# A change to a kernel

A Trainium2 kernel in raw Bass. Each change is traced through the code before it is run; then its result is given, and at the end why.

## The inputs

From the reference program:

~~~python
kernel_name = 'mk_decoder_preln_d1_seqx_r8_440bf5'
~~~

The reference program's inputs, by name, type and shape:

~~~text
x: float32 [32, 64, 512]
ctx_1024: float32 [32, 64, 128]
L0_attn_Wq_d: float32 [512, 12]
L0_attn_bq_d: float32 [12]
L0_attn_W_qk: float32 [12, 128]
L0_attn_b_qk: float32 [128]
L0_attn_Wkv_d: float32 [512, 4]
L0_attn_bkv_d: float32 [4]
L0_attn_Wv_u: float32 [4, 512]
L0_attn_bv_u: float32 [512]
L0_attn_Wo: float32 [512, 512]
L0_attn_bo: float32 [512]
L0_xattn_Wq: float32 [64, 64]
L0_xattn_Wk: float32 [64, 64]
L0_xattn_Wv: float32 [64, 64]
L0_xattn_Wskip: float32 [64, 64]
L0_ffn_lora_A: float32 [8, 16, 512]
L0_ffn_lora_B: float32 [8, 512, 16]
L0_ffn_W: float32 [512, 512]
L0_ffn_bias: float32 [512]
L0_ffn_lora_weights: float32 [8]
~~~

## The kernel

This version passes the check below. Parts that the changes do not touch are left out, as marked.

~~~python
from contextlib import ExitStack
import concourse.bass as bass
from concourse import mybir
F32 = mybir.dt.float32
BF16 = mybir.dt.bfloat16
ALU = mybir.AluOpType
ACT = mybir.ActivationFunctionType
AX_X = mybir.AxisListType.X
P = 128
B, S, D = 32, 64, 512
PAIRS = B * S // P
DC = D // P
H, LAT, QL = 32, 4, 12
HP = H // 2
HD = D // H
CD, CM = S, P
NL, RANK, ALPHA = 8, 16, 32
EPS = 1e-5
# ... lines 19 to 24 stand in the diff
def decoder(nc, io):
    x_d = io["x"].rearrange("b s d -> (b s) d")
    ctx_d = io["ctx_1024"].rearrange("b c m -> (b c) m")
    out_d = io["out"].rearrange("b s d -> (b s) d")
    es = ExitStack()
    with es:
        def sb(name, shape, dt=F32):
# ... lines 32 to 42 stand in the diff
        meanw = sb("meanw", [P, P])
        wqd = sb("wqd", [P, DC, QL])
        w13 = sb("w13", [QL + 1, P])
# ... lines 46 to 55 stand in the diff
        hmask = sb("hmask", [P, DC, H])
        vbd = sb("vbd", [P, DC, H, LAT])
# ... lines 58 to 61 left out
        mout = sb("mout", [P, D])
        cvec = sb("cvec", [P, D])
# ... lines 64 to 73 left out
        lbT = sb("lbT", [P, D])
        lw = sb("lw", [NL, 1])
        spread = sb("spread", [NL, P])
        coef = sb("coef", [P, 1])
        weff = sb("weff", [P, DC, D])
# ... lines 79 to 81 left out
        xin = two("xin", [P, D])
        st1 = sb("st1", [P, 6])
        mv1 = sb("mv1", [P, 2])
        rs1 = sb("rs1", [P, 2])
# ... lines 86 to 98 stand in the diff
        qst = two("qst", [P, H * S], BF16)
        mx0 = two("mx0", [P, 2, HP])
# ... lines 101 to 107 left out
        x1 = sb("x1", [P, D])
        st2 = sb("st2", [P, 6])
        mv2 = two("mv2", [P, 2])
        ve2 = sb("ve2", [P, 1])
        rs2 = two("rs2", [P, 1])
        x1c = two("x1c", [P, D])
        cin = two("cin", [P, CM])
# ... lines 115 to 122 stand in the diff
        pvn = sb("pvn", [P, DC, 2, CD])
        x2T = two("x2T", [P, DC, P])
# ... lines 125 to 128 left out
        x2s = sb("x2s", [P, D])
        x2b = sb("x2b", [P, D])
        y = two("y", [P, D])
        q_scr = [nc.dram_tensor(f"q_scr{u}", (2 * NPART, P, S), BF16, kind="Internal").ap() for u in range(2)]
# ... lines 133 to 142 stand in the diff
        ld_c = [sem(f"s_cin{u}") for u in range(2)]
        q_out = [sem(f"s_qout{u}") for u in range(2)]
        q_in = [sem(f"s_qin{u}") for u in range(2)]
# ... lines 146 to 166 stand in the diff
        @block.sync
        def _(sp):
            sp.dma_start(wqd[:], io["L0_attn_Wq_d"].rearrange("(c p) k -> p c k", p=P)).then_inc(s["ld_attn"], 16)
            sp.dma_start(w13[0:QL, :], io["L0_attn_W_qk"]).then_inc(s["ld_attn"], 16)
# ... lines 171 to 186 stand in the diff
                    sp.dma_start(m_scr[u], mx0T[u][:]).then_inc(m_out[u], 16)
                    sp.wait_ge(m_out[u], nth(n, 1))
                    sp.nop(nofuse=True)
                    for b in range(2):
                        sp.dma_start(qst[u][64 * b + KROWS:64 * b + KALL, :],
                                     m_scr[u].rearrange("(b a h) q -> b a (h q)", b=2, a=NPART)[b]).then_inc(m_in[u], 16)
                def p1_q(n, u):
# ... lines 194 to 200 stand in the diff
                    sp.wait_ge(q_out[u], nth(n, 1))
                    sp.nop(nofuse=True)
                    if has(n, u, 2):
                        sp.wait_ge(s["b0_1"], done(n, u, 2))
                        sp.nop(nofuse=True)
                    for b in range(2):
                        rows = q_scr[u][NPART * b:NPART * (b + 1)].rearrange("a (j h) q -> (a j) (h q)", j=LAT)
# ... lines 208 to 232 stand in the diff
        @block.gpsimd
        def _(pool):
            nc.gpsimd.memset(bq13[:], 1.0).then_inc(s["prep_pool"], 1)
            nc.gpsimd.memset(identf[:], 0.0)
            nc.gpsimd.memset(mhalf[:], -0.5)
# ... lines 238 to 244 stand in the diff
            for u in range(2):
# ... lines 246 to 255 stand in the diff
                                    pattern=[[-1, P]], channel_multiplier=1).then_inc(s["prep_pool"], 1)
# ... lines 257 to 266 stand in the diff
            def rstd(ve, var, out, wait_var, ve_done, rs_done, n, u):
                pool.wait_ge(s[wait_var], done(n, u))
                nc.gpsimd.tensor_tensor(ve, var, epsc[:], ALU.add).then_inc(s[ve_done], 1)
                pool.wait_ge(s[ve_done], done(n, u))
                nc.gpsimd.tensor_tensor(out, ve, mhalf[:], ALU.pow).then_inc(s[rs_done], 1)
            def step(r, n):
                def p1_rstd(n, u):
                    rstd(rs1[:, 1:2], mv1[:, 1:2], rs1[:, 0:1], "mv1", "ve1", "rs1", n, u)
                def p1_residual(n, u):
                    if not has(n, u, 1):
                        pool.wait_ge(s["cvec"], 1)
                    if has(n, u, 2):
                        pool.wait_ge(s["x1"], done(n, u, 2))
# ... lines 280 to 315 stand in the diff
                    nc.gpsimd.tensor_tensor(parts[0], x, one, ALU.mult).then_inc(s[h], 1)
                    pool.wait_ge(s[h], done(n, u))
                    nc.gpsimd.tensor_tensor(rest, x, parts[0], ALU.subtract).then_inc(s[rr], 1)
# ... lines 319 to 322 left out
                def p2_split(n, u):
                    if has(n, u, 1):
                        pool.wait_ge(s["mT0"], done(n, u, 1))
                    split(mx0[u][:], ones[:, 0:2 * HP].rearrange("p (b h) -> p b h", b=2), [mp0[:, :, k, :] for k in range(NPART)], mr0[:],
                          ("mx0_0", "mx0_1"), "mh0", "mm0", "mr0", "ml0", n, u)
                def p3_rstd(n, u):
                    if has(n, u, 2):
                        pool.wait_ge(s["rmat"], done(n, u, 2))
                        pool.wait_ge(s["g"], done(n, u, 2))
# ... lines 332 to 339 stand in the diff
                    rstd(ve3[:], mv3[:, 1:2], rs3[:], "mv3", "ve3", "rs3", n, u)
                def p5_bias(n, u):
                    pool.wait_ge(s["x2s"], done(n, u))
# ... lines 343 to 364 stand in the diff
        @block.scalar
        def _(act):
            act.dma_start(wvu[:], io["L0_attn_Wv_u"]).then_inc(s["ld_vo"], 16)
# ... lines 368 to 379 left out
            act.dma_start(lw[:], io["L0_ffn_lora_weights"].rearrange("(n a) -> n a", a=1)).then_inc(s["ld_ffn"], 16)
            act.dma_start(fbias[:], io["L0_ffn_bias"].rearrange("(a n) -> a n", a=1).broadcast_to([P, D])).then_inc(s["ld_ffn"], 16)
            act.wait_ge(s["wqdT_ps"], 1)
# ... lines 383 to 392 stand in the diff
                nc.scalar.copy(kq[q_, q_], M[2][q_, 0:64])
                nc.scalar.copy(wvbd[q_, q_], M[2][q_, 64:128])
                fin = nc.scalar.copy(wsbd[q_, q_], M[2][q_, 128:192])
            fin.then_inc(s["xw"], 1)
            act.wait_ge(s["mout_ps"], 1)
            nc.scalar.copy(mout[:], M[3][:]).then_inc(s["mout"], 1)
            for k in range(DC):
# ... lines 400 to 420 stand in the diff
                        act.wait_ge(s["b0_1"], done(n, u, 2))
                    nc.scalar.copy(cst[u][:], M[0][:].bitcast(BF16)[:, 0:P]).then_inc(s["cst"], 1)
                def p2_max(n, u):
                    act.wait_ge(s["mT0"], done(n, u))
                    if has(n, u, 2):
                        act.wait_ge(m_out[u], nth(n - 1, 1))
                    nc.scalar.copy(mx0T[u][:], M[1][:].bitcast(BF16)[0:2 * NPART * HP, 0:P]).then_inc(s["mx0T"], 1)
                def p3_exp(n, u, k):
                    act.wait_ge(s[f"b0_{k}"], done(n, u))
                    if has(n, u, 1):
                        act.wait_ge(s["pv0"], done(n, u, 1))
                    nc.scalar.activation(p0[:, k * WIDE:(k + 1) * WIDE], W[k][:], ACT.Exp,
                                         scale=float(LAT) ** -0.5).then_inc(s[f"e0_{k}"], 1)
                def p3_ctx(n, u):
                    act.wait_ge(s["ctxTb"], done(n, u))
                    if has(n, u, 1):
                        act.wait_ge(s["o"], done(n, u, 1))
                    nc.scalar.copy(ctxT[0:64, :], M[1][0:64, 0:P]).then_inc(s["ctx_lo"], 1)
                    nc.scalar.copy(ctxT[64:128, :], M[2][64:128, 0:P]).then_inc(s["ctx_hi"], 1)
# ... lines 440 to 448 left out
                def p4_exp(n, u):
                    act.wait_ge(s["xb"], done(n, u))
                    if has(n, u, 1):
                        act.wait_ge(s["pv1"], done(n, u, 1))
                    nc.scalar.activation(pt[:].rearrange("p b n -> p (b n)"), W[1][:], ACT.Exp,
                                         scale=float(CD) ** -0.5).then_inc(s["e1"], 1)
                def p5_x2(n, u):
                    act.wait_ge(s["x2"], done(n, u))
                    act.wait_ge(s["st3"], done(n, u))
# ... lines 458 to 493 stand in the diff
                ins = nc.vector.tensor_tensor(vbd[:, c], hmask[:, c].unsqueeze(2).broadcast_to([P, H, LAT]),
                                              wvuT[:, c].unsqueeze(1).broadcast_to([P, H, LAT]), ALU.mult)
            ins.then_inc(s["vbd"], 1)
            dve.wait_ge(s["coef"], 1)
            dve.wait_ge(s["lbT_ps"], 1)
            nc.vector.tensor_scalar(lbT[:], W[0][:, 0:D], coef[:], None, ALU.mult).then_inc(s["lbT"], 1)
            dve.wait_ge(s["cvec_ps"], 1)
            nc.vector.tensor_tensor(cvec[:], W[0][:, 512:1024], bo[:], ALU.add).then_inc(s["cvec"], 1)
# ... lines 502 to 504 left out
                nc.vector.tensor_tensor(weff[:, k], M[k % 2][:], weff[:, k], ALU.add).then_inc(s["weff"], 1)
            dve.wait_ge(s["wmean_ps"], 1)
            for k in range(DC):
                nc.vector.tensor_tensor(weff[:, k], weff[:, k], M[2][:], ALU.subtract).then_inc(s["wcen"], 1)
            def step(r, n):
                def p1_norm(n, u):
# ... lines 511 to 514 left out
                    nc.vector.bn_aggr(mv1[:], st1[:]).then_inc(s["mv1"], 1)
                def p1_xn(n, u):
                    dve.wait_ge(s["rs1"], done(n, u))
# ... lines 518 to 523 stand in the diff
                        dve.wait_ge(s["ml0"], done(n, u, 2))
                    nc.vector.tensor_reduce(mx0[u][:, b, :], W[b][:].rearrange("p (h k) -> p h k", k=S), AX_X, ALU.max)\
                        .then_inc(s[f"mx0_{b}"], 1)
                def p3_ctx(n, u):
# ... lines 528 to 535 left out
                def p3_x1(n, u):
                    dve.wait_ge(s["o"], done(n, u))
                    dve.wait_ge(s["x0b"], done(n, u))
                    nc.vector.tensor_tensor(x1[:], M[2][:], x0b[u][:], ALU.add).then_inc(s["x1"], 1)
# ... lines 540 to 550 left out
                    nc.vector.tensor_scalar(x1c[u][:], x1[:], mv2[u][:, 0:1], None, ALU.subtract).then_inc(s["x1c"], 1)
                def p4_max(n, u):
                    dve.wait_ge(s["xa"], done(n, u))
                    if has(n, u, 1):
# ... lines 555 to 560 stand in the diff
                        dve.wait_ge(s["skip"], done(n, u, 1))
                    nc.vector.scalar_tensor_tensor(rmat[:], wsbd[:], rs2[u][:], identf[:], ALU.mult, ALU.add).then_inc(s["rmat"], 1)
                def p4_x2(n, u):
# ... lines 564 to 577 left out
                def p5_stats(n, u):
# ... lines 579 to 585 left out
                def p5_y(n, u):
                    dve.wait_ge(s["ffn"], done(n, u))
                    dve.wait_ge(s["rs3"], done(n, u))
                    dve.wait_ge(s["x2b"], done(n, u))
# ... lines 590 to 617 stand in the diff
            mm = nc.tensor.matmul
            tr = nc.tensor.transpose
            pe.wait_ge(s["prep_pool"], 4)
# ... lines 621 to 625 left out
            pe.wait_ge(s["ld_ffn"], 128)
            for c in range(DC):
                ins = tr(M[1][:, c * LAT:(c + 1) * LAT], wvu[:, c * P:(c + 1) * P], identf[0:LAT, 0:LAT])
# ... lines 629 to 635 stand in the diff
                ins = mm(M[0][:, c * P:(c + 1) * P], wqdT[:, c * P:(c + 1) * P], w13p[0:QL, :], start=True, stop=True)
            ins.then_inc(s["wqc_ps"], 1)
            pe.wait_ge(s["ld_x"], 112)
# ... lines 639 to 665 left out
            ins.then_inc(s["wmean_ps"], 1)
            pe.wait_ge(s["wcen"], DC)
# ... lines 668 to 674 stand in the diff
                    ins.then_inc(s["xT"], 1)
# ... lines 676 to 688 stand in the diff
                        pe.wait_ge(s["pvn" if b == 0 else "e1"], done(n, u, 3))
                    elif has(n, u, 2):
# ... lines 691 to 695 left out
                    rows = slice(64 * b, 64 * b + KROWS)
# ... lines 697 to 700 left out
                def p2_maxT(n, u):
# ... lines 702 to 742 left out
                def p3_out(n, u):
                    pe.wait_ge(s["ctx_lo"], done(n, u))
                    pe.wait_ge(s["ctx_hi"], done(n, u))
                    mm(M[2][:], ctxT[:], mout[:], start=True, stop=True).then_inc(s["o"], 1)
                def p4_gv(n, u):
                    pe.wait_ge(s["x1"], done(n, u))
                    pe.wait_ge(ld_c[u], nth(n, 1))
                    mm(M[2][:, 0:CM], kq[:], cin[u][:], start=True, stop=True)
                    mm(M[2][:, CM:CM + P], cin[u][:], wvbd[:], start=True, stop=True).then_inc(s["gv"], 1)
                def p4_a(n, u):
# ... lines 753 to 758 left out
                    for b in range(2):
                        rows = slice(64 * b, 64 * b + 64)
                        for c in range(DC):
                            col = b * 512 + c * P
                            ins = mm(W[0][:, col:col + P], x1c[u][rows, c * P:(c + 1) * P], g[rows, :], start=True, stop=True)
                    ins.then_inc(s["xa"], 1)
                def p4_b(n, u):
                    if not last(n, u):
                        pe.wait_ge(s["e0_1"], done(n, u, -1))
                    else:
# ... lines 769 to 783 stand in the diff
                    pe.wait_ge(s["rmat"], done(n, u))
                    for c in range(DC):
                        ins = mm(M[3][:, c * P:(c + 1) * P], x1c[u][:, c * P:(c + 1) * P], rmat[:], start=True, stop=True)
                    ins.then_inc(s["skip"], 1)
                def p4_values(n, u):
# ... lines 789 to 791 left out
                    for b in range(2):
                        for c in range(DC):
                            col = b * 512 + c * (CD + 1)
                            ins = mm(W[0][:, col:col + CD + 1], pt[:, b, c * P:(c + 1) * P], v65[u][:, b, :], start=True, stop=True)
                    ins.then_inc(s["pv1"], 1)
                def p5_x2(n, u):
                    pe.wait_ge(s["x2T"], done(n, u))
# ... lines 799 to 843 stand in the diff
        "L0_xattn_Wv", "L0_xattn_Wskip", "L0_ffn_lora_A", "L0_ffn_lora_B", "L0_ffn_W", "L0_ffn_bias",
        "L0_ffn_lora_weights"]
def kernel(**inputs):
# ... lines 847 to 851 left out
    arrays, io = {}, {}
    for name in _INS:
        a = _np.ascontiguousarray(inputs[name])
        arrays[f"in_{name}"] = a
        io[name] = nc.dram_tensor(f"in_{name}", a.shape, _mybir.dt.from_np(a.dtype), kind="ExternalInput").ap()
# ... lines 857 to 860 left out
~~~

## The check

Each version is built for the chip and then run in the instruction-level simulator with its race detector on. The run must end, and the outputs must be finite and agree with the reference within bounds. A version can fail by a data race, a semaphore race, a deadlock, NaN or inf, wrong values, a read of memory that it has not written, or a refusal by the build. The simulator fills memory that was never written with NaN and refuses most reads of bytes that still belong to an earlier tile.

## Change 1, to the kernel above

~~~diff
--- before.py
+++ after.py
@@ -19,6 +19,7 @@
 NPART = 3
 KROWS = NPART * NPART * LAT
 KALL = KROWS + NPART
+MROWS = DC * 2 * NPART
 WIDE = 2 * 512
 def done(n, u, back=0):
     return 2 * n + (u + 1 - back)
@@ -32,11 +33,14 @@
             return es.enter_context(nc.sbuf_tensor(name, shape, dt))
         def sem(name):
             return es.enter_context(nc.semaphore(name))
+        cmask = sb("cmask", [MROWS, DC, P])
+        bsel4 = sb("bsel4", [MROWS, DC, 2])
+        nsel = sb("nsel", [MROWS, 2])
+        nselb = sb("nselb", [MROWS, 2], BF16)
         identf = sb("identf", [P, P])
         ident = sb("ident", [P, P], BF16)
-        negid = sb("negid", [P, P], BF16)
         half36 = sb("half36", [P, 2, KROWS], BF16)
-        half5 = sb("half5", [P, 2, LAT + 1])
+        half5 = sb("half5", [P, 2, LAT])
         mhalf = sb("mhalf", [P, 1])
         epsc = sb("epsc", [P, 1])
         ones = sb("ones", [P, P])
@@ -46,10 +50,8 @@
         w13p = sb("w13p", [QL + 1, P])
         bq13 = sb("bq13", [QL + 1, 1])
         wqdT = sb("wqdT", [QL, D])
-        wqc = sb("wqc", [P, DC, P])
-        bqc = sb("bqc", [P, 1])
-        wkv = sb("wkv", [P, DC, LAT])
-        bkv = sb("bkv", [P, LAT])
+        wqc = sb("wqc", [P, DC, P + LAT])
+        bqc = sb("bqc", [P, P + LAT])
         wvu = sb("wvu", [LAT, D])
         vT = sb("vT", [P, DC * LAT + DC])
         wvuT = vT[:, 0:DC * LAT].rearrange("p (c j) -> p c j", j=LAT)
@@ -86,13 +88,10 @@
         xn = two("xn", [P, D])
         x0b = two("x0b", [P, D])
         xnT = sb("xnT", [P, DC, P])
-        q32 = sb("q32", [P, P])
-        qr = sb("qr", [P, 2, S])
+        qc = sb("qc", [P, P + LAT])
+        qr = sb("qr", [P, P + LAT])
+        qcp = sb("qcp", [P, NPART, P + LAT], BF16)
         qpart = two("qpart", [P, 2, NPART, S], BF16)
-        c32 = sb("c32", [P, LAT])
-        c5 = sb("c5", [P, LAT + 1])
-        cr = sb("cr", [P, LAT])
-        cs = sb("cs", [P, NPART, NPART, LAT], BF16)
         ctile = two("ctile", [P, 2, S], BF16)
         cbd = two("cbd", [P, 2, LAT + 1])
         cst = two("cst", [P, P], BF16)
@@ -115,8 +114,9 @@
         g = sb("g", [P, CM])
         v65 = two("v65", [P, 2, CD + 1])
         mx1 = sb("mx1", [P, 2, DC])
-        mr1 = sb("mr1", [P, 2, DC])
-        mp1 = sb("mp1", [P, NPART, 2, DC], BF16)
+        mr1 = sb("mr1", [P, DC, 2])
+        mp1 = sb("mp1", [P, DC, 2, NPART], BF16)
+        mexp = sb("mexp", [MROWS, DC, P], BF16)
         pt = sb("pt", [P, 2, D])
         rmat = sb("rmat", [P, P])
         rden1 = sb("rden1", [P, 2, DC])
@@ -133,10 +133,10 @@
         m_scr = [nc.dram_tensor(f"m_scr{u}", (2 * NPART * HP, P), BF16, kind="Internal").ap() for u in range(2)]
         W = [es.enter_context(nc.psum_tensor(f"wide{k}", [P, WIDE], F32)) for k in range(2)]
         M = [es.enter_context(nc.psum_tensor(f"bank{k}", [P, 512], F32)) for k in range(4)]
-        names = """ld_attn ld_vo ld_x ld_ffn prep_pool wqdT_ps wvuT_ps cols_ps wqc_ps xw_ps lbT_ps mout_ps w13p halves cvec_ps wT_ps lora_ps wmean_ps wqdT wvuT coef wqc xw mout wT vbd lbT cvec weff wcen
-        st1 mv1 ve1 rs1 xn xT xnT x0b qc q32 qh c32 qr qm ql c5 ch cr cm cl cbd ctile cstT cst
+        names = """ld_attn ld_vo ld_x ld_ffn prep_pool wqdT_ps wvuT_ps cols_ps wqc_ps xw_ps lbT_ps mout_ps w13p halves bsel4 nsel nselb cvec_ps wT_ps lora_ps wmean_ps wqdT wvuT coef wqc xw mout wT vbd lbT cvec weff wcen
+        st1 mv1 ve1 rs1 xn xT xnT x0b qc_ps qc qh qr qm ql cbd ctile qT qpart cstT cst
         a0_0 a0_1 mx0_0 mx0_1 mh0 mr0 mm0 ml0 mT0 mx0T b0_0 b0_1 e0_0 e0_1 pv0 rden0 ctxn ctxTa ctxTb ctx_lo ctx_hi
-        o x1 st2 mv2 ve2 rs2 x1c gv g v xa mx1 mh1 mr1 mm1 ml1 xb e1 rmat skip pv1 rden1 pvn x2T
+        o x1 st2 mv2 ve2 rs2 x1c gv g v xa mx1 mh1 mr1 mm1 ml1 mT1 mexp xb e1 rmat skip pv1 rden1 pvn x2T
         x2 st3 mv3 ve3 rs3 x2s ffn x2b y"""
         s = {n: sem("s_" + n) for n in names.split()}
         ld_x = [sem(f"s_xin{u}") for u in range(2)]
@@ -146,21 +146,22 @@
         m_out = [sem(f"s_mout{u}") for u in range(2)]
         m_in = [sem(f"s_min{u}") for u in range(2)]
         y_out = [sem(f"s_stored{u}") for u in range(2)]
-        steps = PAIRS + 4
+        PHASES = 6
+        FIRST = PHASES + 2
         def run(eng, step):
             def pairs(i):
-                return [(i - k) // 2 if 0 <= i - k < PAIRS else None for k in range(5)]
-            for i in range(6):
+                return [(i - k) // 2 if 0 <= i - k < PAIRS else None for k in range(PHASES)]
+            for i in range(FIRST):
                 step(i % 2, pairs(i))
-            with eng.Fori(3, PAIRS // 2) as j:
+            with eng.Fori(FIRST // 2, PAIRS // 2) as j:
                 for r in range(2):
-                    step(r, [j + (r - k) // 2 if (r - k) // 2 else j for k in range(5)])
-            for i in range(PAIRS, steps):
+                    step(r, [j + (r - k) // 2 if (r - k) // 2 else j for k in range(PHASES)])
+            for i in range(PAIRS, PAIRS + PHASES - 1):
                 step(i % 2, pairs(i))
         def has(n, u, back):
             return not isinstance(n, int) or 2 * n + u >= back
-        def last(n, u):
-            return isinstance(n, int) and 2 * n + u == PAIRS - 1
+        def last(n, u, ahead=1):
+            return isinstance(n, int) and 2 * n + u + ahead >= PAIRS
         def nth(n, k):
             return n * (16 * k) + 16 * k
         block = es.enter_context(nc.Block())
@@ -171,16 +172,9 @@
             sp.dma_start(w13[QL:QL + 1, :], io["L0_attn_b_qk"].rearrange("(a n) -> a n", a=1)).then_inc(s["ld_attn"], 16)
             sp.wait_ge(s["prep_pool"], 1)
             sp.dma_start(bq13[0:QL, :], io["L0_attn_bq_d"].rearrange("(n a) -> n a", a=1)).then_inc(s["ld_attn"], 16)
-            sp.dma_start(wkv[:], io["L0_attn_Wkv_d"].rearrange("(c p) k -> p c k", p=P)).then_inc(s["ld_attn"], 16)
-            sp.dma_start(bkv[:], io["L0_attn_bkv_d"].rearrange("(a n) -> a n", a=1).broadcast_to([P, LAT])).then_inc(s["ld_attn"], 16)
+            sp.dma_start(wqc[:, :, P:P + LAT], io["L0_attn_Wkv_d"].rearrange("(c p) k -> p c k", p=P)).then_inc(s["ld_attn"], 16)
+            sp.dma_start(bqc[:, P:P + LAT], io["L0_attn_bkv_d"].rearrange("(a n) -> a n", a=1).broadcast_to([P, LAT])).then_inc(s["ld_attn"], 16)
             def step(r, n):
-                def p1_load(n, u):
-                    if has(n, u, 2):
-                        sp.wait_ge(s["xn"], done(n, u, 2))
-                        sp.nop(nofuse=True)
-                        sp.wait_ge(s["x0b"], done(n, u, 2))
-                        sp.nop(nofuse=True)
-                    sp.dma_start(xin[u][:], x_d[bass.ds((n * 2 + u) * P, P), :]).then_inc(ld_x[u], 16)
                 def p2_max(n, u):
                     sp.wait_ge(s["mx0T"], done(n, u))
                     sp.nop(nofuse=True)
@@ -194,7 +188,7 @@
                     if has(n, u, 2):
                         sp.wait_ge(q_in[u], nth(n - 1, 6))
                         sp.nop(nofuse=True)
-                    sp.wait_ge(s["ql"], done(n, u))
+                    sp.wait_ge(s["qpart"], done(n, u))
                     sp.nop(nofuse=True)
                     sp.dma_start(q_scr[u].rearrange("k p q -> p k q"),
                                  qpart[u][:].rearrange("p b a q -> p (b a) q")).then_inc(q_out[u], 16)
@@ -208,25 +202,16 @@
                         for part in range(NPART):
                             r0 = 64 * b + part * NPART * LAT
                             sp.dma_start(qst[u][r0:r0 + NPART * LAT, :], rows).then_inc(q_in[u], 16)
-                def p4_load(n, u):
-                    if has(n, u, 2):
-                        sp.wait_ge(s["gv"], done(n, u, 2))
-                        sp.nop(nofuse=True)
-                    sp.dma_start(cin[u][:], ctx_d[bass.ds((n * 2 + u) * P, P), :]).then_inc(ld_c[u], 16)
                 def p5_store(n, u):
                     sp.wait_ge(s["y"], done(n, u))
                     sp.nop(nofuse=True)
                     sp.dma_start(out_d[bass.ds((n * 2 + u) * P, P), :], y[u][:]).then_inc(y_out[u], 16)
-                if n[0] is not None:
-                    p1_load(n[0], r)
                 if n[2] is not None:
-                    p4_load(n[2], r)
+                    p2_max(n[2], r)
                 if n[1] is not None:
-                    p2_max(n[1], 1 - r)
-                if n[0] is not None:
-                    p1_q(n[0], r)
-                if n[4] is not None:
-                    p5_store(n[4], r)
+                    p1_q(n[1], 1 - r)
+                if n[5] is not None:
+                    p5_store(n[5], 1 - r)
             run(sp, step)
             for u in range(2):
                 sp.wait_ge(y_out[u], nth(PAIRS // 2 - 1, 1))
@@ -238,7 +223,6 @@
             nc.gpsimd.memset(epsc[:], EPS)
             nc.gpsimd.memset(ones[:], 1.0)
             nc.gpsimd.memset(meanw[:], 1.0 / D)
-            nc.gpsimd.memset(c5[:], 1.0)
             for t_ in (half36, half5, kq, wvbd, wsbd):
                 nc.gpsimd.memset(t_[:], 0.0)
             nc.gpsimd.memset(spread[:], 1.0)
@@ -246,10 +230,17 @@
                 nc.gpsimd.memset(ctile[u][:], 0.0)
                 nc.gpsimd.memset(qst[u][:], 0.0)
                 nc.gpsimd.memset(v65[u][:], 1.0)
+                nc.gpsimd.memset(cbd[u][:], 0.0)
+            nc.gpsimd.memset(cmask[:], 1.0)
+            nc.gpsimd.memset(bsel4[:], 1.0)
             nc.gpsimd.memset(hmask[:], 1.0).then_inc(s["prep_pool"], 1)
             pool.wait_ge(s["prep_pool"], 2)
             nc.gpsimd.affine_select(out=hmask[:], in_=hmask[:], compare_op=ALU.is_ge, fill=0.0, base=0,
                                     pattern=[[P, DC], [-HD, 2], [-2 * HD, HP]], channel_multiplier=1)
+            nc.gpsimd.affine_select(out=cmask[:], in_=cmask[:], compare_op=ALU.is_ge, fill=0.0, base=0,
+                                    pattern=[[-2 * NPART, DC], [0, P]], channel_multiplier=1)
+            nc.gpsimd.affine_select(out=bsel4[:], in_=bsel4[:], compare_op=ALU.is_ge, fill=0.0, base=0,
+                                    pattern=[[-2 * NPART, DC], [-NPART, 2]], channel_multiplier=1)
             nc.gpsimd.affine_select(out=spread[:], in_=spread[:], compare_op=ALU.is_ge, fill=0.0, base=0,
                                     pattern=[[1, P]], channel_multiplier=-RANK)
             nc.gpsimd.affine_select(out=identf[:], in_=identf[:], compare_op=ALU.not_equal, fill=1.0, base=0,
@@ -257,10 +248,13 @@
             pool.wait_ge(s["prep_pool"], 3)
             nc.gpsimd.affine_select(out=hmask[:], in_=hmask[:], compare_op=ALU.is_ge, fill=0.0, base=HD - 1,
                                     pattern=[[-P, DC], [HD, 2], [2 * HD, HP]], channel_multiplier=-1)
+            nc.gpsimd.affine_select(out=cmask[:], in_=cmask[:], compare_op=ALU.is_ge, fill=0.0, base=2 * NPART - 1,
+                                    pattern=[[2 * NPART, DC], [0, P]], channel_multiplier=-1)
+            nc.gpsimd.affine_select(out=bsel4[:], in_=bsel4[:], compare_op=ALU.is_ge, fill=0.0, base=NPART - 1,
+                                    pattern=[[2 * NPART, DC], [NPART, 2]], channel_multiplier=-1).then_inc(s["bsel4"], 1)
             nc.gpsimd.affine_select(out=spread[:], in_=spread[:], compare_op=ALU.is_ge, fill=0.0, base=RANK - 1,
                                     pattern=[[-1, P]], channel_multiplier=RANK)
-            nc.gpsimd.tensor_copy(ident[:], identf[:])
-            nc.gpsimd.tensor_scalar(negid[:], identf[:], -1.0, 0.0, ALU.mult, ALU.add).then_inc(s["prep_pool"], 1)
+            nc.gpsimd.tensor_copy(ident[:], identf[:]).then_inc(s["prep_pool"], 1)
             pool.wait_ge(s["ld_attn"], 96)
             nc.gpsimd.tensor_copy(w13p[:].rearrange("c (j h) -> c j h", j=LAT),
                                   w13[:].rearrange("c (h j) -> c j h", j=LAT)).then_inc(s["w13p"], 1)
@@ -280,36 +274,28 @@
                     pool.wait_ge(ld_x[u], nth(n, 1))
                     nc.gpsimd.tensor_tensor(x0b[u][:], xin[u][:], cvec[:], ALU.add).then_inc(s["x0b"], 1)
                 def p1_q(n, u):
+                    one = ones[:, 0:1].broadcast_to([P, P + LAT])
                     pool.wait_ge(s["qh"], done(n, u))
-                    nc.gpsimd.tensor_tensor(qr[:], q32[:].rearrange("p (b q) -> p b q", b=2), qpart[u][:, :, 0, :], ALU.subtract).then_inc(s["qr"], 1)
+                    if has(n, u, 1):
+                        pool.wait_ge(s["qT"], done(n, u, 1))
+                    nc.gpsimd.tensor_tensor(qr[:], qc[:], qcp[:, 0, :], ALU.subtract).then_inc(s["qr"], 1)
+                    if has(n, u, 2):
+                        pool.wait_ge(s["pv0"], done(n, u, 2))
+                    nc.gpsimd.tensor_tensor(cbd[u][:, :, 0:LAT], qc[:, P:P + LAT].unsqueeze(1).broadcast_to([P, 2, LAT]),
+                                            half5[:], ALU.mult).then_inc(s["cbd"], 1)
                     pool.wait_ge(s["qr"], done(n, u))
-                    nc.gpsimd.tensor_tensor(qpart[u][:, :, 1, :], qr[:], ones[:].rearrange("p (b q) -> p b q", b=2), ALU.mult).then_inc(s["qm"], 1)
+                    nc.gpsimd.tensor_tensor(qcp[:, 1, :], qr[:], one, ALU.mult).then_inc(s["qm"], 1)
                     pool.wait_ge(s["qm"], done(n, u))
-                    nc.gpsimd.tensor_tensor(qpart[u][:, :, 2, :], qr[:], qpart[u][:, :, 1, :], ALU.subtract).then_inc(s["ql"], 1)
-                def p1_c(n, u):
-                    pool.wait_ge(s["c32"], done(n, u))
-                    nc.gpsimd.tensor_tensor(c5[:, 0:LAT], c32[:], bkv[:], ALU.add).then_inc(s["c5"], 1)
-                    pool.wait_ge(s["c5"], done(n, u))
-                    c_all = c5[:, 0:LAT].unsqueeze(1).broadcast_to([P, NPART, LAT])
-                    r_all = cr[:].unsqueeze(1).broadcast_to([P, NPART, LAT])
-                    ones12 = ones[:, 0:NPART * LAT].rearrange("p (a j) -> p a j", j=LAT)
-                    nc.gpsimd.tensor_tensor(cs[:, 0], c_all, ones12, ALU.mult).then_inc(s["ch"], 1)
-                    if has(n, u, 2):
-                        pool.wait_ge(s["pv0"], done(n, u, 2))
-                    nc.gpsimd.tensor_tensor(cbd[u][:], c5[:].unsqueeze(1).broadcast_to([P, 2, LAT + 1]),
-                                            half5[:], ALU.mult).then_inc(s["cbd"], 1)
-                    pool.wait_ge(s["ch"], done(n, u))
-                    nc.gpsimd.tensor_tensor(cr[:], c5[:, 0:LAT], cs[:, 0, 0], ALU.subtract).then_inc(s["cr"], 1)
-                    pool.wait_ge(s["cr"], done(n, u))
-                    nc.gpsimd.tensor_tensor(cs[:, 1], r_all, ones12, ALU.mult).then_inc(s["cm"], 1)
-                    pool.wait_ge(s["cm"], done(n, u))
-                    nc.gpsimd.tensor_tensor(cs[:, 2], r_all, cs[:, 1], ALU.subtract).then_inc(s["cl"], 1)
-                    pool.wait_ge(s["cl"], done(n, u))
+                    nc.gpsimd.tensor_tensor(qcp[:, 2, :], qr[:], qcp[:, 1, :], ALU.subtract).then_inc(s["ql"], 1)
                     if has(n, u, 2):
                         pool.wait_ge(s["cstT"], done(n, u, 2))
-                    nc.gpsimd.tensor_tensor(ctile[u][:, :, 0:KROWS],
-                                            cs[:].rearrange("p b a j -> p (b a j)").unsqueeze(1).broadcast_to([P, 2, KROWS]),
-                                            half36[:], ALU.mult).then_inc(s["ctile"], 1)
+                    pool.wait_ge(s["ql"], done(n, u))
+                    for b in range(2):
+                        ins = nc.gpsimd.tensor_tensor(
+                            ctile[u][:, b, 0:KROWS].rearrange("p (k a j) -> p k a j", k=NPART, a=NPART),
+                            qcp[:, :, P:P + LAT].unsqueeze(2).broadcast_to([P, NPART, NPART, LAT]),
+                            half36[:, b, :].rearrange("p (k a j) -> p k a j", k=NPART, a=NPART), ALU.mult)
+                    ins.then_inc(s["ctile"], 1)
                 def split(x, one, parts, rest, sx, h, mid, rr, low, n, u):
                     for k in sx:
                         pool.wait_ge(s[k], done(n, u))
@@ -332,8 +318,9 @@
                     rstd(ve2[:], mv2[u][:, 1:2], rs2[u][:], "mv2", "ve2", "rs2", n, u)
                 def p4_split(n, u):
                     if has(n, u, 1):
-                        pool.wait_ge(s["xb"], done(n, u, 1))
-                    split(mx1[:], ones[:, 0:2 * DC].rearrange("p (b c) -> p b c", b=2), [mp1[:, k] for k in range(NPART)], mr1[:], ("mx1",), "mh1", "mm1", "mr1", "ml1", n, u)
+                        pool.wait_ge(s["mT1"], done(n, u, 1))
+                    split(mx1[:].rearrange("p b c -> p c b"), ones[:, 0:2 * DC].rearrange("p (c b) -> p c b", b=2),
+                          [mp1[:, :, :, k] for k in range(NPART)], mr1[:], ("mx1",), "mh1", "mm1", "mr1", "ml1", n, u)
                 def p5_rstd(n, u):
                     if has(n, u, 1):
                         pool.wait_ge(s["y"], done(n, u, 1))
@@ -343,22 +330,22 @@
                     if has(n, u, 1):
                         pool.wait_ge(s["y"], done(n, u, 1))
                     nc.gpsimd.tensor_tensor(x2b[:], x2s[:], fbias[:], ALU.add).then_inc(s["x2b"], 1)
+                if n[2] is not None:
+                    p2_split(n[2], r)
+                if n[1] is not None:
+                    p1_q(n[1], 1 - r)
+                if n[5] is not None:
+                    p5_rstd(n[5], 1 - r)
+                if n[5] is not None:
+                    p5_bias(n[5], 1 - r)
                 if n[0] is not None:
                     p1_rstd(n[0], r)
-                if n[1] is not None:
-                    p2_split(n[1], 1 - r)
-                if n[4] is not None:
-                    p5_rstd(n[4], r)
-                    p5_bias(n[4], r)
-                if n[0] is not None:
-                    p1_q(n[0], r)
-                    p1_c(n[0], r)
-                if n[3] is not None:
-                    p4_split(n[3], 1 - r)
+                if n[4] is not None:
+                    p4_split(n[4], r)
                 if n[0] is not None:
                     p1_residual(n[0], r)
-                if n[2] is not None:
-                    p3_rstd(n[2], r)
+                if n[3] is not None:
+                    p3_rstd(n[3], 1 - r)
             pool.wait_ge(s["halves"], 1)
             pool.wait_ge(s["ld_ffn"], 16 * 8)
             run(pool, step)
@@ -383,10 +370,10 @@
             nc.scalar.copy(wqdT[:], M[0][0:QL, :]).then_inc(s["wqdT"], 1)
             act.wait_ge(s["cols_ps"], 1)
             nc.scalar.copy(vT[:], M[1][:, 0:DC * LAT + DC]).then_inc(s["wvuT"], 1)
-            nc.scalar.copy(bqc[:], M[1][:, 32:33])
+            nc.scalar.copy(bqc[:, 0:P], M[1][:, 128:128 + P])
             nc.scalar.mul(coef[:], M[1][:, 33:34], float(ALPHA) / RANK).then_inc(s["coef"], 1)
             act.wait_ge(s["wqc_ps"], 1)
-            nc.scalar.copy(wqc[:].rearrange("p c n -> p (c n)"), M[0][:]).then_inc(s["wqc"], 1)
+            nc.scalar.copy(wqc[:, :, 0:P], M[0][:].rearrange("p (c n) -> p c n", c=DC)).then_inc(s["wqc"], 1)
             act.wait_ge(s["xw_ps"], 1)
             for b in range(2):
                 q_ = slice(64 * b, 64 * b + 64)
@@ -400,21 +387,36 @@
                 act.wait_ge(s["wT_ps"], k + 1)
                 nc.scalar.copy(weff[:, k], W[k // 2][:, (k % 2) * 512:(k % 2) * 512 + 512]).then_inc(s["wT"], 1)
             def step(r, n):
+                def p1_load(n, u):
+                    if has(n, u, 2):
+                        act.wait_ge(s["xn"], done(n, u, 2))
+                        act.nop(nofuse=True)
+                        act.wait_ge(s["x0b"], done(n, u, 2))
+                        act.nop(nofuse=True)
+                    act.dma_start(xin[u][:], x_d[bass.ds((n * 2 + u) * P, P), :]).then_inc(ld_x[u], 16)
+                def p4_load(n, u):
+                    if has(n, u, 2):
+                        act.wait_ge(s["gv"], done(n, u, 2))
+                        act.nop(nofuse=True)
+                    act.dma_start(cin[u][:], ctx_d[bass.ds((n * 2 + u) * P, P), :]).then_inc(ld_c[u], 16)
                 def p1_xT(n, u):
                     act.wait_ge(s["xT"], done(n, u))
                     if has(n, u, 1):
-                        act.wait_ge(s["qc"], done(n, u, 1))
+                        act.wait_ge(s["qc_ps"], done(n, u, 1))
                     nc.scalar.copy(xnT[:].rearrange("p c t -> p (c t)"), M[0][:]).then_inc(s["xnT"], 1)
                 def p1_q(n, u):
                     act.wait_ge(s["qc"], done(n, u))
                     if has(n, u, 1):
-                        act.wait_ge(s["qr"], done(n, u, 1))
-                        act.wait_ge(s["c5"], done(n, u, 1))
-                    nc.scalar.activation(q32[:], M[0][:, 0:P], ACT.Identity, bias=bqc[:]).then_inc(s["q32"], 1)
+                        act.wait_ge(s["qT"], done(n, u, 1))
+                        act.wait_ge(s["ctile"], done(n, u, 1))
+                    nc.scalar.copy(qcp[:, 0, :], qc[:]).then_inc(s["qh"], 1)
+                def p1_qT(n, u):
+                    act.wait_ge(s["cstT"], done(n, u))
                     if has(n, u, 2):
                         act.wait_ge(q_out[u], nth(n - 1, 1))
-                    nc.scalar.activation(qpart[u][:, :, 0, :], M[0][:, 0:P].rearrange("p (b q) -> p b q", b=2), ACT.Identity, bias=bqc[:]).then_inc(s["qh"], 1)
-                    nc.scalar.copy(c32[:], M[0][:, P:P + LAT]).then_inc(s["c32"], 1)
+                    nc.scalar.copy(qpart[u][:].rearrange("p b a q -> p a b q"),
+                                   M[0][:].bitcast(BF16)[:, P:P + NPART * P].rearrange("p (a b q) -> p a b q", a=NPART, b=2))\
+                        .then_inc(s["qpart"], 1)
                 def p1_c(n, u):
                     act.wait_ge(s["cstT"], done(n, u))
                     if has(n, u, 2):
@@ -458,36 +460,48 @@
                     if has(n, u, 1):
                         act.wait_ge(s["x2b"], done(n, u, 1))
                     nc.scalar.activation(x2s[:], M[3][:], ACT.Identity, bias=mv2[u][:, 0:1]).then_inc(s["x2s"], 1)
-                if n[3] is not None:
-                    p4_gv(n[3], 1 - r)
                 if n[0] is not None:
-                    p1_xT(n[0], r)
-                if n[4] is not None:
-                    p5_x2(n[4], r)
+                    p1_load(n[0], r)
+                if n[3] is not None:
+                    p4_load(n[3], 1 - r)
+                if n[1] is not None:
+                    p1_xT(n[1], 1 - r)
+                if n[4] is not None:
+                    p4_gv(n[4], r)
+                if n[3] is not None:
+                    p3_exp(n[3], 1 - r, 0)
+                if n[1] is not None:
+                    p1_q(n[1], 1 - r)
+                if n[5] is not None:
+                    p5_x2(n[5], 1 - r)
+                if n[3] is not None:
+                    p3_exp(n[3], 1 - r, 1)
                 if n[2] is not None:
-                    p3_exp(n[2], r, 0)
-                if n[0] is not None:
-                    p1_q(n[0], r)
-                if n[2] is not None:
-                    p3_exp(n[2], r, 1)
+                    p2_max(n[2], r)
                 if n[1] is not None:
-                    p2_max(n[1], 1 - r)
-                if n[0] is not None:
-                    p1_c(n[0], r)
-                if n[2] is not None:
-                    p3_ctx(n[2], r)
-                if n[3] is not None:
-                    p4_exp(n[3], 1 - r)
+                    p1_qT(n[1], 1 - r)
+                if n[1] is not None:
+                    p1_c(n[1], 1 - r)
+                if n[3] is not None:
+                    p3_ctx(n[3], 1 - r)
+                if n[4] is not None:
+                    p4_exp(n[4], r)
             run(act, step)
         @block.vector
         def _(dve):
             dve.wait_ge(s["prep_pool"], 2)
             for b in range(2):
+                for u in range(2):
+                    nc.vector.memset(cbd[u][64 * b:64 * b + 64, b, LAT:LAT + 1], 1.0)
                 nc.vector.memset(half36[64 * b:64 * b + 64, b, :], 1.0)
                 nc.vector.memset(half5[64 * b:64 * b + 64, b, :], 1.0)
                 for u in range(2):
                     ins = nc.vector.memset(ctile[u][64 * b:64 * b + 64, b, KROWS:KALL], -1.0)
             ins.then_inc(s["halves"], 1)
+            dve.wait_ge(s["bsel4"], 1)
+            nc.vector.tensor_reduce(nsel[:], bsel4[:].rearrange("p c b -> p b c"), AX_X, ALU.add).then_inc(s["nsel"], 1)
+            dve.wait_ge(s["nsel"], 1)
+            nc.vector.tensor_scalar(nselb[:], nsel[:], -1.0, None, ALU.mult).then_inc(s["nselb"], 1)
             dve.wait_ge(s["wvuT"], 1)
             dve.wait_ge(s["prep_pool"], 4)
             for c in range(DC):
@@ -518,6 +532,13 @@
                     if has(n, u, 2):
                         dve.wait_ge(s["xT"], done(n, u, 2))
                     nc.vector.tensor_scalar(xn[u][:], xin[u][:], mv1[:, 0:1], rs1[:, 0:1], ALU.subtract, ALU.mult).then_inc(s["xn"], 1)
+                def p1_qc(n, u):
+                    dve.wait_ge(s["qc_ps"], done(n, u))
+                    if has(n, u, 1):
+                        dve.wait_ge(s["qr"], done(n, u, 1))
+                        dve.wait_ge(s["cbd"], done(n, u, 1))
+                        dve.wait_ge(s["qh"], done(n, u, 1))
+                    nc.vector.tensor_tensor(qc[:], M[0][:, 0:P + LAT], bqc[:], ALU.add).then_inc(s["qc"], 1)
                 def p2_max(n, u, b):
                     dve.wait_ge(s[f"a0_{b}"], done(n, u))
                     if has(n, u, 2):
@@ -555,6 +576,12 @@
                         dve.wait_ge(s["ml1"], done(n, u, 1))
                     nc.vector.tensor_reduce(mx1[:].rearrange("p b c -> p (b c)"), W[0][:].rearrange("p (c m) -> p c m", m=CM),
                                             AX_X, ALU.max).then_inc(s["mx1"], 1)
+                def p4_expand(n, u):
+                    dve.wait_ge(s["mT1"], done(n, u))
+                    if has(n, u, 1):
+                        dve.wait_ge(s["xb"], done(n, u, 1))
+                    nc.vector.tensor_tensor(mexp[:], M[0][:].bitcast(BF16)[0:MROWS, 0:P].unsqueeze(1).broadcast_to([MROWS, DC, P]),
+                                            cmask[:], ALU.mult).then_inc(s["mexp"], 1)
                 def p4_rmat(n, u):
                     dve.wait_ge(s["rs2"], done(n, u))
                     if has(n, u, 1):
@@ -590,28 +617,32 @@
                     if has(n, u, 2):
                         dve.wait_ge(y_out[u], nth(n - 1, 1))
                     nc.vector.scalar_tensor_tensor(y[u][:], M[3][:], rs3[:], x2b[:], ALU.mult, ALU.add).then_inc(s["y"], 1)
-                if n[3] is not None:
-                    p4_rmat(n[3], 1 - r)
+                if n[2] is not None:
+                    p2_max(n[2], r, 0)
+                if n[2] is not None:
+                    p2_max(n[2], r, 1)
+                if n[1] is not None:
+                    p1_qc(n[1], 1 - r)
+                if n[5] is not None:
+                    p5_stats(n[5], 1 - r)
                 if n[0] is not None:
                     p1_norm(n[0], r)
-                if n[1] is not None:
-                    p2_max(n[1], 1 - r, 0)
+                if n[4] is not None:
+                    p4_max(n[4], r)
+                if n[3] is not None:
+                    p3_ctx(n[3], 1 - r)
                 if n[0] is not None:
                     p1_xn(n[0], r)
-                if n[1] is not None:
-                    p2_max(n[1], 1 - r, 1)
-                if n[4] is not None:
-                    p5_stats(n[4], r)
-                if n[2] is not None:
-                    p3_ctx(n[2], r)
-                if n[4] is not None:
-                    p5_y(n[4], r)
-                if n[3] is not None:
-                    p4_max(n[3], 1 - r)
-                if n[2] is not None:
-                    p3_x1(n[2], r)
-                if n[3] is not None:
-                    p4_x2(n[3], 1 - r)
+                if n[4] is not None:
+                    p4_expand(n[4], r)
+                if n[5] is not None:
+                    p5_y(n[5], 1 - r)
+                if n[3] is not None:
+                    p3_x1(n[3], 1 - r)
+                if n[4] is not None:
+                    p4_rmat(n[4], r)
+                if n[4] is not None:
+                    p4_x2(n[4], r)
             run(dve, step)
         @block.tensor
         def _(pe):
@@ -629,7 +660,7 @@
             ins = tr(M[1][:, DC * LAT:DC * LAT + DC], bvr[:], identf[0:DC, 0:DC])
             ins.then_inc(s["wvuT_ps"], 1)
             pe.wait_ge(s["w13p"], 1)
-            mm(M[1][:, 32:33], w13p[:], bq13[:], start=True, stop=True)
+            mm(M[1][:, 128:128 + P], bq13[:].broadcast_to([QL + 1, P]), w13p[:], start=True, stop=True)
             mm(M[1][:, 33:34], spread[:], lw[:], start=True, stop=True).then_inc(s["cols_ps"], 1)
             pe.wait_ge(s["wqdT"], 1)
             for c in range(DC):
@@ -668,7 +699,9 @@
             def step(r, n):
                 def p1_xT(n, u):
                     pe.wait_ge(s["xn"], done(n, u))
-                    if has(n, u, 1):
+                    if has(n, u, 4):
+                        pe.wait_ge(s["mexp"], done(n, u, 4))
+                    elif has(n, u, 1):
                         pe.wait_ge(s["cst"], done(n, u, 1))
                     for c in range(DC):
                         ins = tr(M[0][:, c * P:(c + 1) * P], xn[u][:, c * P:(c + 1) * P], identf[:])
@@ -676,13 +709,14 @@
                 def p1_qc(n, u):
                     pe.wait_ge(s["xnT"], done(n, u))
                     for c in range(DC):
-                        mm(M[0][:, 0:P], wqc[:, c], xnT[:, c], start=(c == 0), stop=(c == DC - 1))
-                    for c in range(DC):
-                        ins = mm(M[0][:, P:P + LAT], xnT[:, c], wkv[:, c], start=(c == 0), stop=(c == DC - 1))
-                    ins.then_inc(s["qc"], 1)
+                        ins = mm(M[0][:, 0:P + LAT], xnT[:, c], wqc[:, c], start=(c == 0), stop=(c == DC - 1))
+                    ins.then_inc(s["qc_ps"], 1)
                 def p1_cT(n, u):
+                    pe.wait_ge(s["ql"], done(n, u))
+                    for k in range(NPART):
+                        ins = tr(M[0][:].bitcast(BF16)[:, (1 + k) * P:(2 + k) * P], qcp[:, k, 0:P], ident[:])
+                    ins.then_inc(s["qT"], 1)
                     pe.wait_ge(s["ctile"], done(n, u))
-                    pe.wait_ge(s["c32"], done(n, u))
                     tr(M[0][:].bitcast(BF16)[:, 0:P], ctile[u][:].rearrange("p b k -> p (b k)"), ident[:]).then_inc(s["cstT"], 1)
                 def p2_scores(n, u, b):
                     if has(n, u, 3):
@@ -769,15 +803,19 @@
                         pe.wait_ge(s["e1"], done(n, u, 1))
                     for b in range(2):
                         rows = slice(64 * b, 64 * b + 64)
-                        mm(W[1][:, b * 512:(b + 1) * 512], g[rows, :], x1c[u][rows, :], start=True, stop=False, skip_group_check=True)
+                        mm(W[1][:, b * 512:(b + 1) * 512], g[rows, :], x1c[u][rows, :], start=True, stop=False)
+                    pe.wait_ge(s["mexp"], done(n, u))
+                    for b in range(2):
+                        ins = mm(W[1][:, b * 512:(b + 1) * 512], nselb[:, b:b + 1].broadcast_to([MROWS, P]),
+                                 mexp[:].rearrange("p c n -> p (c n)"), start=False, stop=True)
+                    ins.then_inc(s["xb"], 1)
+                def p4_maxT(n, u):
+                    if not last(n, u, 3):
+                        pe.wait_ge(s["cst"], done(n, u, -3))
+                    else:
+                        pe.wait_ge(s["mexp"], done(n, u, 1))
                     pe.wait_ge(s["ml1"], done(n, u))
-                    for b in range(2):
-                        for c in range(DC):
-                            col = b * 512 + c * P
-                            for k in range(NPART):
-                                ins = mm(W[1][:, col:col + P], mp1[:, k, b, c:c + 1].broadcast_to([P, P]), negid[:],
-                                         start=False, stop=(k == NPART - 1), skip_group_check=True)
-                    ins.then_inc(s["xb"], 1)
+                    tr(M[0][:].bitcast(BF16)[0:MROWS, 0:P], mp1[:].rearrange("p c b k -> p (c b k)"), ident[:]).then_inc(s["mT1"], 1)
                 def p4_skip(n, u):
                     if has(n, u, 1):
                         pe.wait_ge(s["y"], done(n, u, 1))
@@ -799,45 +837,53 @@
                     for c in range(DC):
                         ins = tr(M[3][:, c * P:(c + 1) * P], x2T[u][:, c, :], identf[:])
                     ins.then_inc(s["x2"], 1)
-                def p5_ffn(n, u):
-                    pe.wait_ge(s["x2s"], done(n, u))
-                    for c in range(DC):
+                def p5_ffn(n, u, half):
+                    if half == 0:
+                        pe.wait_ge(s["x2s"], done(n, u))
+                    for c in range(half * DC // 2, (half + 1) * DC // 2):
                         ins = mm(M[3][:], x2T[u][:, c, :], weff[:, c], start=(c == 0), stop=(c == DC - 1))
-                    ins.then_inc(s["ffn"], 1)
-                if n[3] is not None:
-                    p4_gv(n[3], 1 - r)
+                    if half == 1:
+                        ins.then_inc(s["ffn"], 1)
                 if n[1] is not None:
-                    p2_scores(n[1], 1 - r, 0)
-                    p2_scores(n[1], 1 - r, 1)
-                if n[4] is not None:
-                    p5_x2(n[4], r)
-                if n[0] is not None:
-                    p1_xT(n[0], r)
+                    p1_xT(n[1], 1 - r)
+                if n[4] is not None:
+                    p4_gv(n[4], r)
                 if n[2] is not None:
-                    p3_scores(n[2], r, 0)
-                if n[0] is not None:
-                    p1_qc(n[0], r)
+                    p2_scores(n[2], r, 0)
                 if n[2] is not None:
-                    p3_scores(n[2], r, 1)
-                if n[4] is not None:
-                    p5_ffn(n[4], r)
+                    p2_scores(n[2], r, 1)
                 if n[1] is not None:
-                    p2_maxT(n[1], 1 - r)
+                    p1_qc(n[1], 1 - r)
+                if n[5] is not None:
+                    p5_x2(n[5], 1 - r)
+                if n[3] is not None:
+                    p3_scores(n[3], 1 - r, 0)
+                if n[3] is not None:
+                    p3_scores(n[3], 1 - r, 1)
+                if n[4] is not None:
+                    p4_a(n[4], r)
                 if n[2] is not None:
-                    p3_values(n[2], r)
-                if n[3] is not None:
-                    p4_a(n[3], 1 - r)
-                if n[0] is not None:
-                    p1_cT(n[0], r)
-                if n[2] is not None:
-                    p3_ctxT(n[2], r)
-                if n[3] is not None:
-                    p4_b(n[3], 1 - r)
-                if n[2] is not None:
-                    p3_out(n[2], r)
-                if n[3] is not None:
-                    p4_skip(n[3], 1 - r)
-                    p4_values(n[3], 1 - r)
+                    p2_maxT(n[2], r)
+                if n[3] is not None:
+                    p3_values(n[3], 1 - r)
+                if n[1] is not None:
+                    p1_cT(n[1], 1 - r)
+                if n[5] is not None:
+                    p5_ffn(n[5], 1 - r, 0)
+                if n[3] is not None:
+                    p3_ctxT(n[3], 1 - r)
+                if n[4] is not None:
+                    p4_maxT(n[4], r)
+                if n[5] is not None:
+                    p5_ffn(n[5], 1 - r, 1)
+                if n[3] is not None:
+                    p3_out(n[3], 1 - r)
+                if n[4] is not None:
+                    p4_b(n[4], r)
+                if n[4] is not None:
+                    p4_skip(n[4], r)
+                if n[4] is not None:
+                    p4_values(n[4], r)
             run(pe, step)
 _INS = ["x", "ctx_1024", "L0_attn_Wq_d", "L0_attn_bq_d", "L0_attn_W_qk", "L0_attn_b_qk", "L0_attn_Wkv_d",
         "L0_attn_bkv_d", "L0_attn_Wv_u", "L0_attn_bv_u", "L0_attn_Wo", "L0_attn_bo", "L0_xattn_Wq", "L0_xattn_Wk",
~~~

### Trace

1. The diff, in order.
- Constants: MROWS = 4·2·3 = 24.
- Buffers: cmask, bsel4, nsel, nselb, mexp, qc and qcp are added. wqc and bqc are widened to P+LAT, half5 is cut to LAT, mp1 and mr1 are re-laid. negid, wkv, bkv, q32, c32, c5, cr and cs go.
- Semaphores: bsel4, nsel, nselb, qc_ps, qT, qpart, mT1 and mexp are added.
- Schedule: PHASES = 6, FIRST = 8, Fori(4, 8), tail steps 16..20, and `last` takes `ahead`.
- Sync: the x and ctx loads leave; the order is p2_max(n[2]), p1_q(n[1]), p5_store(n[5]).
- Pool: new masks, new p1_q, re-laid p4_split, and a new order in step.
- Act: the two loads arrive, with new p1_q and p1_qT and a new order.
- DVE: cbd ones, nsel/nselb, p1_qc, p4_expand and a new order.
- PE: M[0] now carries xT, qc, the q and c transposes and the max transpose; p4_b uses mexp; p5_ffn is in halves; new order.

2. Loop indices. Pair p has phase k in step p + k. In the Fori, step 2j + r gives index j + (r−k)//2, and u is r for even k, 1−r for odd k. All calls match. Steps 0..7, then 8..15, then 16..20 carry pair 15 through phase 5. This is consistent.

3. Masks. bsel4[r,c,b] is 1 for 0 ≤ r − 6c − 3b ≤ 2, and mp1 flattens to row 6c + 3b + k. The reduction over c gives nsel[r,b], and `nselb` is −1 where b matches. cmask keeps rows 6c..6c+5. The product therefore subtracts the three parts of the right maximum. `pool.wait_ge(s["prep_pool"], 3)` separates the two selects, and `dve.wait_ge(s["bsel4"], 1)` also follows the cmask select on the Pool queue. The values are right.

4. cbd. Is the ones column overwritten by the Pool memset? The memset stands before the hmask memset whose increment makes prep_pool 2, and DVE waits for 2. Later Pool writes touch only `[:, :, 0:LAT]`, after `pool.wait_ge(s["halves"], 1)`. The column survives.

5. M[0] reuse. In step i PE writes xT(i−1), qc(i−1), cT(i−1), then maxT(i−4). `p4_maxT` waits for cst of pair i−1 through done(n,u,−3); `last(n, u, 3)` turns on from pair 13, where phase 1 has no pair left, and mexp of the pair before is the last user. xT of pair p waits for mexp of p−4, which belongs to step p. The p1_cT transposes wait for `ql`, which follows qc's read of the bank. The bank is handed over in order on the printed lines.

6. Phase distances that changed. Phases 2 to 5 keep their distances from one another, but phase 0 (load, norm, xn, residual) now stands three steps before p3, where it stood two before. Which waits tie phase 0 to p3? The residual does:
`if has(n, u, 2): pool.wait_ge(s["x1"], done(n, u, 2))`.
The hunk in that region starts below this line, so it stands. Pair p is the residual in step p; x1 of pair p−2 is issued by DVE in step (p−2)+3 = p+1. Before the change it was issued in step p. So Pool in step p waits for DVE work of step p+1. Is that merely skew, or a cycle?

7. First trips with numbers. Steps 0 and 1: residual(0) and residual(1) have no x1 wait. Step 2: n = [1, 0, 0, None, None, None], r = 0. Pool runs p2_split(pair 0), p1_q(pair 1), p1_rstd(pair 2), then p1_residual(pair 2). There has(1, 0, 2) is true and done(1, 0, 2) = 2 + 1 − 2 = 1, so Pool waits for x1 ≥ 1. Only `p3_x1` increments x1, for pair 0, and n[3] is None in step 2.

8. DVE in step 2: p2_max(pair 0), p1_qc(pair 1), p1_norm(pair 2), p1_xn(pair 2). Pool gave rs1 = 3 before its residual, so DVE can leave step 2. Step 3, with n = [1, 1, 0, 0, None, None] and r = 1: p2_max(pair 1), p1_qc(pair 2), p1_norm(pair 3), p3_ctx(pair 0), then `p1_xn(n[0], r)` for pair 3, whose first line is `dve.wait_ge(s["rs1"], done(n, u))` with done(1, 1) = 4. `p3_x1` for pair 0 stands after it in the printed order.

9. Who gives rs1 its fourth increment? Only `rstd(...)` in p1_rstd of pair 3, on Pool in step 3, with its own instructions behind `p1_residual(pair 2)` on the same in-order Pool queue. Pool is held at x1 ≥ 1; DVE is held at rs1 ≥ 4; x1 becomes 1 only past that DVE wait. Each needs the other.

10. Could something else free it? x1 starts at 0 and has one incrementing instruction. Could DVE stop even earlier? In step 3 p1_qc(pair 2) depends on PE's xT and qc of pair 2, and its waits on `qr`, `cbd` and `qh` are for pair 1, which Pool finished in step 2. An earlier stop would be a hang as well. The wait in `p1_xn` is unconditional, so no timing avoids the cycle. Moving the loads to Act does not alter it.

11. Other new operands, briefly. PE reads nselb as [24, P] by broadcast and mexp as [24, 512] bf16, contraction 24, output one bank. Pool touches no PSUM. The qT copy reads PSUM as bf16 and writes SBUF. nselb is written on DVE before any mexp, and PE waits for mexp before reading it. Nothing here stops the build on the printed lines.

12. Weighing: masks, M[0] handovers and indices hold. The cycle between the residual's x1 wait and DVE's rs1 wait is met at pair 2 on every schedule, before any output is stored. The forecast is that the run stops with Pool and DVE waiting on each other.

Verdict before the run: it deadlocks (chance of passing: 3 in 100).

### Result

The version deadlocked.

~~~text
DeadlockException: Deadlock detected!
simulate(): machine quiescent with 10 timeline(s) still parked — deadlock:
  Core 0: PE waits for PL, PL waits for DVE, DVE waits for PE.
  The program has branches, so an instruction said to be still to come may never run.
  Core 0: PE is stuck at I-2471 (Matmult, kernel.py:741): s_ml0 (Sem160) is 1 and must be >= 2. PL I-468 (TensorTensor, kernel.py:308) would add 1, but comes 6 instructions after I-457, where PL is stuck; 8 more instructions would add to it.
  Core 0: PL is stuck at I-457 (EventSemaphore, just before kernel.py:275): s_x1 (Sem175) is 0 and must be >= 1. DVE I-1633 (TensorTensor, kernel.py:560) would add 1, but comes 5 instructions after I-1625, where DVE is stuck; 9 more instructions would add to it.
  Core 0: DVE is stuck at I-1625 (Reciprocal, kernel.py:551): s_pv0 (Sem167) is 0 and must be >= 1. PE I-2491 (Matmult, kernel.py:763) would add 1, but comes 17 instructions after I-2471, where PE is stuck; 9 more instructions would add to it.
  Core 0: SP is stuck at I-89 (EventSemaphore, just before kernel.py:181): s_mx0T (Sem162) is 1 and must be >= 2. ACT I-1062 (TensorCopy, kernel.py:429) would add 1, but ACT is stuck at it; 8 more instructions would 
~~~

## Trying a fix

Steps 6 and 7 found the fault: PL's I-457 wants s_x1 at 1. The message closes the loop earlier than step 9: DVE I-1625 wants s_pv0 1, PE I-2471 wants s_ml0 2, owed by PL I-468. Residual must move to phase 1, keeping its x0b guard.

~~~diff
--- before.py
+++ after.py
@@ -343,6 +343,6 @@
                 if n[4] is not None:
                     p4_split(n[4], r)
-                if n[0] is not None:
-                    p1_residual(n[0], r)
+                if n[1] is not None:
+                    p1_residual(n[1], 1 - r)
                 if n[3] is not None:
                     p3_rstd(n[3], 1 - r)
~~~

In step i the residual of pair i-1 now waits for x1 of pair i-3, which DVE gives in that step; p3_rstd, next on Pool, already needs mv2 of that pair. Pool's p2_split, p1_rstd and p4_split stand ahead. The load of pair i needs x0b of pair i-2, from step i-1. The remaining risk is a second fault in the new PE order or a left-out wait, never yet reached by a run. Chance of passing: 83 in 100.

The patched version passed the check.

The run confirms that the patched version ends, with agreeing outputs and no race report, in the simulator; it was not run on a chip. The patch cures the fault: the `x1` wait stays and now asks for work of its own step. It gives up the early residual, so `xin` is held a step longer. Further `x0b` buffers with a widened wait would be another place. The single hunk was tested alone.

## Why change 1 failed

The rule that decides the case is that an in-order queue may wait only for work that needs nothing behind that wait on the same queue. It comes from the code: the queues are in order, and each wait that is emitted holds its queue. Before the change, `p3_x1` of pair p−2 was issued in step p, the step of the residual that waited for it, so that wait did not ask for work of a later step.

The Trainium skill's page on debugging hangs names unsatisfiable semaphore waits as a cause, so a chip would hang too (not run).

The trace in hindsight. The forecast was right, and it named the wait at fault, though not the ring that formed. Steps 6 and 7 decided it.

Step 9 is false in "DVE is held at rs1 ≥ 4": DVE is parked earlier, at the wait for `pv0` in `p3_ctx` of pair 0, and the ring closes through PE. The rs1 cycle is in the code but is not reached. Step 12 repeats the error where it says that this cycle is met at pair 2 on every schedule.

Step 10 asked about an earlier stop yet examined only `p1_qc`; its answer that an earlier stop hangs too holds. It also credits `qh` to Pool, but Act raises it, in `p1_q`; this does not change the outcome. The patched version passed, which bears out, in the simulator, the conclusions of steps 3 to 5. The waits of `p2_maxT` and of DVE's `p3_ctx` stand on left-out lines.

To carry over. When a software pipeline gains a stage, recompute for each cross-stage back-wait the step in which its producer is now issued. Check, above all where that is later than the waiter's step, whether the producer's queue needs anything that stands behind the waiter, through third engines too.
